# A change to a kernel

A Trainium2 kernel in raw Bass. Each change is traced through the code before it is run; then its result is given, and at the end why.

## The inputs

From the reference program:

~~~python
kernel_name = 'mk_gnn_preln_d4_gnn_r16_18b6f2'
~~~

The reference program's inputs, by name, type and shape:

~~~text
x: float32 [3125, 128]
src: int32 [100000]
dst: int32 [100000]
edge_attr_16: float32 [100000, 16]
edge_type_8: int32 [100000]
edge_weight: float32 [100000]
L0_gnn_W: float32 [128, 128]
L0_gnn_att_src: float32 [8, 16]
L0_gnn_att_dst: float32 [8, 16]
L0_gnn_bias: float32 [128]
L0_gnn_gamma: float32 [128]
L0_gnn_beta: float32 [128]
L1_gnn_comp1: float32 [8, 8]
L1_gnn_V1: float32 [8, 128, 128]
L1_gnn_bias1: float32 [128]
L1_gnn_comp2: float32 [8, 8]
L1_gnn_V2: float32 [8, 128, 128]
L1_gnn_bias2: float32 [128]
L2_gnn_Wq: float32 [128, 512]
L2_gnn_bq: float32 [512]
L2_gnn_Wk: float32 [128, 512]
L2_gnn_bk: float32 [512]
L2_gnn_Wv: float32 [128, 512]
L2_gnn_bv: float32 [512]
L2_gnn_Wskip: float32 [128, 128]
L2_gnn_bskip: float32 [128]
L2_gnn_Wbeta: float32 [384]
L2_gnn_gn_weight: float32 [128]
L2_gnn_gn_bias: float32 [128]
L2_gnn_gn_mean_scale: float32 [128]
L3_gnn_ee_w1: float32 [16, 128]
L3_gnn_ee_b1: float32 [128]
L3_gnn_ee_g1: float32 [128]
L3_gnn_ee_bb1: float32 [128]
L3_gnn_ee_w2: float32 [128, 128]
L3_gnn_ee_b2: float32 [128]
L3_gnn_mlp_w1: float32 [128, 128]
L3_gnn_mlp_b1: float32 [128]
L3_gnn_mlp_g1: float32 [128]
L3_gnn_mlp_bb1: float32 [128]
L3_gnn_mlp_w2: float32 [128, 128]
L3_gnn_mlp_b2: float32 [128]
L3_gnn_mlp_g2: float32 [128]
L3_gnn_mlp_bb2: float32 [128]
~~~

## The kernel

This version passes the check below. Parts that the changes do not touch are left out, as marked.

~~~python
from contextlib import ExitStack
import concourse.bass as bass
from concourse import mybir
F32 = mybir.dt.float32
I32 = mybir.dt.int32
ALU = mybir.AluOpType
ACT = mybir.ActivationFunctionType
AX_X = mybir.AxisListType.X
P = 128
N = 3125
E = 100000
D = 128
NT = -(-N // P)
NLAST = N - (NT - 1) * P
NP = NT * P
SUPER = 2 * P
ST = -(-E // SUPER)
SS = 416
K = 2 * SS
SETS = K // 8
NQ = 4
JB = 104
assert ST + NT - 1 <= SS and SS == 4 * JB and SETS % NQ == 0
BIG = 1.0e30
# ... lines 25 to 27 left out
NW = NT * D
ARENA = 30720
def build(nc, t, out):
    ctx = ExitStack()
    with ctx:
# ... lines 33 to 35 left out
        def sem(name):
            stage_sems.append(nc.alloc_semaphore(name=name))
            return stage_sems[-1]
        def end_stage():
            nc.clear_and_free_semaphores(stage_sems)
            stage_sems.clear()
            nc.all_engine_barrier()
# ... lines 43 to 46 left out
        HT = sb("HT", [P, NP])
        idx_src = sb("idx_src", [P, K], I32)
        idx_rel = sb("idx_rel", [P, K], I32)
        drel = sb("drel", [P, K])
        wgt = sb("wgt", [P, K])
        pen = sb("pen", [P, K])
        ntile = sb("ntile", [1, SS], I32)
        estep = sb("estep", [1, SS], I32)
        att = sb("att", [P, K * 8])
        ident = sb("ident", [P, P])
        ones = sb("ones", [P, P])
        lastmask = sb("lastmask", [P, P])
        iota_row = sb("iota_row", [P, P])
        pidx = sb("pidx", [P, 1])
        small = sb("small", [P, 192])
        A = sb("arena", [P, ARENA])
        PS = ctx.enter_context(nc.psum_tensor("PS", [P, 4096], F32))
        drel_rows = dram("drel_rows", [SS, SUPER])
        key_rows = dram("key_rows", [SS, SUPER])
        n_rows = dram("n_rows", [4, JB], I32)
        e_rows = dram("e_rows", [4, JB], I32)
        tab0 = dram("tab0", [NP, 136])
# ... lines 69 to 71 left out
        spill0 = dram("spill0", [SETS, P, 8 * 136])
# ... lines 73 to 80 left out
        EW = small[0:17, 0:D]
        def v3(ap, n=D):
            return ap.rearrange("p (t f) -> p t f", f=n)
        def bc_in(ap, n):
            return ap.unsqueeze(len(ap.shape)).to_broadcast(list(ap.shape) + [n])
        def bc_mid(ap, n):
            return ap.unsqueeze(1).to_broadcast([ap.shape[0], n, ap.shape[1]])
        def bcast_load(eng, dst, src):
            return eng.dma_start(dst, src.partition_broadcast(P))
        def load_tiles(eng, row, at, top):
            _, values = nc.values_load_multi_w_load_instructions(row[0:1, bass.ds(at, 4)], engines=[eng], min_val=0, max_val=top,
                skip_runtime_bounds_check_because="stage_setup clamps every tile number to 0..NT - 1 on chip")
            return values
        class Chain:
            def __init__(self, name, eng):
                self.sem, self.n, self.eng = sem(name), 0, eng
            def __call__(self, ins):
                self.n += 1
                ins.then_inc(self.sem, 1)
                self.eng.wait_ge(self.sem, self.n)
# ... lines 101 to 278 left out
                    def _(pe):
                        transpose_tiles(pe, H, s_h, s_t)
# ... lines 281 to 344 left out
        def after(i, q, n=1):
            return i + (q + n) // NQ, (q + n) % NQ, i * NQ + (q + n)
        def stage_scores(name, heads, table, width, node_tab, node_w, spill, aside=None):
# ... lines 348 to 365 left out
            with nc.Block() as block:
                @block.gpsimd
                def _(pool):
                    gather_sets(pool, name, table, idx_src, G, width, idx_now, full,
                                [(read_done, 1), (spilled, 16)])
# ... lines 371 to 401 left out
                    def load_dst(i, q, s):
                        sp.dma_start(DB[q % 2], rows[0:1, bass.ds(s * 1024, 1024)].to_broadcast([P, 1024])
                                     ).then_inc(db_full[q % 2], 16)
# ... lines 405 to 448 left out
                def _(dve):
# ... lines 450 to 456 left out
                    def onehots(i, q, s):
                        dve.wait_ge(db_full[q % 2], i * (8 * NQ) + (16 * (q // 2) + 16))
                        dve.wait_ge(mm_done, s + (1 - 2 + CR))
                        nc.vector.tensor_scalar(MT[q % 2], DB[q % 2], pidx[:, 0:1], None,
                                                ALU.is_equal).then_inc(mt_done, 1)
                    def step(i, q, s, more):
# ... lines 463 to 468 left out
                        if heads == 8:
                            dve.wait_ge(mm_done, s + 1 + CR)
                            p3 = PS[:, (q % 2) * 512:(q % 2) * 512 + 64].rearrange("p (k h) -> p k h", h=8)
                            a3 = t1.rearrange("p (k h) -> p k h", h=8)
# ... lines 473 to 510 left out
        def stage_softmax(name, heads):
            C = P // heads
            L = K * P // C
            XS, KEY, RST, SC = (A[:, i * 6656:i * 6656 + L] for i in range(4))
# ... lines 515 to 517 left out
            pq = A[:, 29216:29218]
            a3 = att[:, 0:K * heads].rearrange("p (k h) -> p k h", h=heads)
# ... lines 520 to 529 left out
            with nc.Block() as block:
# ... lines 531 to 597 left out
                def _(dve):
# ... lines 599 to 614 left out
                    cont, single, link, run = w
# ... lines 616 to 635 left out
        def stage_aggregate(name, acc, chunks, heads=0, spill=None, width=D, table=None, idx=None,
                            edge_w=None):
            W = sum(chunks)
            o = acc[1]
            ACC = A[:, acc[0]:acc[0] + NT * W]
            G = A[:, o:o + NQ * 8 * width]
            o += NQ * 8 * width
            M = [A[:, o + 1024 * i:o + 1024 * (i + 1)] for i in range(2)]
            o += 2048
            Y = [A[:, o + 8 * W * i:o + 8 * W * (i + 1)] for i in range(2)] if heads or edge_w is not None else None
# ... lines 646 to 652 left out
            RG = 4 if len(chunks) == 2 or edge_w is not None else 8
            full = [sem(f"{name}_g{q}") for q in range(NQ)]
            attr_full = [sem(f"{name}_at{q}") for q in range(NQ)]
            m_done, y_done, sum_done, add_done, z_done, r_done = (sem(name + x) for x in
# ... lines 657 to 662 left out
            with nc.Block() as block:
# ... lines 664 to 683 left out
                if heads:
                    @block.gpsimd
                    def _(pool):
                        pool.sem_inc(y_done, CR)
                        with pool.Fori(0, SETS // NQ) as i:
                            for q in range(NQ):
# ... lines 690 to 694 left out
                                p3 = att[:, bass.ds(s * (8 * heads), 8 * heads)].rearrange("p (k h) -> p k h", h=heads)
# ... lines 696 to 710 left out
                    def _(pool):
                        gather_sets(pool, name, table, idx, G, width, idx_now, full,
                                    [(sum_done, 4) if edge_w is None else (r_done, 1)])
# ... lines 714 to 751 left out
                def _(pe):
# ... lines 753 to 763 left out
                    def step(i, q, s, more):
# ... lines 765 to 775 left out
                        for u in range(4):
# ... lines 777 to 786 left out
                            ins.then_inc(sum_done, 1)
# ... lines 788 to 792 left out
                def _(dve):
                    ch = Chain(name + "_c0", dve)
                    ch(dve.memset(ACC, 0.0))
                    if edge_w is not None:
# ... lines 797 to 799 left out
                        dve.sem_inc(s_ones, 1)
                    dve.sem_inc(add_done, CR)
                    def prepare(i, q, s, load=lambda: None):
                        dve.wait_ge(sum_done, s * 4 + (4 - 8 + CR))
                        if heads:
                            nc.vector.tensor_tensor(v3(M[q % 2]), bc_mid(iota_row[:], 8),
                                                    bc_in(drel[:, bass.ds(s * 8, 8)], P), ALU.is_equal
                                                    ).then_inc(m_done, 1)
                        else:
# ... lines 809 to 815 left out
                            ins.then_inc(m_done, 1)
                        tiles = load()
                        return tiles
                    def add_up(q, s, tiles):
                        for u, n in enumerate(tiles):
                            ss = s * 4 + u
                            dve.wait_ge(sum_done, ss + 1 + CR)
                            if heads == 8:
                                dve.wait_ge(add_done, ss * 2 + CR)
                                a = ACC[:, bass.ds(n * W, W)]
# ... lines 826 to 828 left out
                            for v in range(2):
                                dve.wait_ge(add_done, ss * 2 + (v - 1 + CR))
                                lo, hi = ((0, W // 2), (W // 2, W))[v]
                                b = region(q * 4 + u, v if lead == 2 else 0) + (0 if lead == 2 else lo)
                                a = ACC[:, bass.ds(n * W + lo, hi - lo)]
                                nc.vector.tensor_tensor(a, a, PS[:, b:b + hi - lo], ALU.add).then_inc(add_done, 1)
                    def tiles_of(s):
                        return load_tiles(mybir.EngineType.DVE, ntile, s * 4, NT - 1)
                    def step(i, q, s, more):
                        if more:
                            tiles = prepare(*after(i, q), lambda: tiles_of(s))
                        else:
                            tiles = tiles_of(s)
                        add_up(q, s, tiles)
# ... lines 843 to 848 stand in the diff
            M = [att[:, 1024 * i:1024 * (i + 1)] for i in range(RM)]
            src, typ = HT[:, 0:2 * ST].bitcast(I32), HT[:, 2 * ST:4 * ST].bitcast(I32)
            pos = HT[0:1, 2368:2368 + SS].bitcast(I32)
            zeros = A[:, 30208:30720]
            full = [sem(f"{name}_g{q}") for q in range(RG)]
            s_ix, s_rows, s_pos = sem(name + "_ix"), sem(name + "_rows"), sem(name + "_pos")
            m_done, sum_done, s_zero = sem(name + "_m"), sem(name + "_s"), sem(name + "_z")
            with nc.Block() as block:
                @block.sync
                def _(sp):
# ... lines 859 to 861 left out
                    if aside:
                        aside.loads(sp)
                        aside.slots(sp)
                        aside.stores(sp)
                if aside:
                    @block.scalar
                    def _(act):
                        aside.scalar(act)
                @block.gpsimd
                def _(pool):
                    pool.wait_ge(s_rows, 1)
                    for g in range(GROUPS_N):
                        if g >= RG:
                            pool.wait_ge(sum_done, g - RG + 7)
                        for c in range(8 * g, min(8 * g + 8, 2 * ST)):
                            o = (c % (8 * RG)) * D
                            pool.indirect_dma_start(
                                out=G[:, o:o + D], out_offset=None, in_=table,
                                in_offset=bass.IndirectOffsetOnAxis(ap=src[:, c:c + 1], axis=0)
                            ).then_inc(full[g % RG], 16)
                @block.vector
                def _(dve):
# ... lines 884 to 887 left out
                    else:
                        dve.wait_ge(s_ix, 16)
                        dve.sem_inc(s_rows, 1)
                    dve.tensor_scalar(pos, estep[:], 4 * RG - 1, None, ALU.bitwise_and).then_inc(s_pos, 1)
                    dve.memset(zeros, 0.0).then_inc(s_zero, 1)
                    for s in range(SETS):
# ... lines 894 to 896 left out
                        if s >= RM:
                            dve.wait_ge(sum_done, s - RM + 1)
# ... lines 899 to 906 left out
                        ins.then_inc(m_done, 1)
                @block.tensor
                def _(pe):
                    parts = aside.tensor(pe) if aside else {}
                    pe.wait_ge(s_zero, 1)
# ... lines 912 to 914 left out
                    for s in range(SETS):
                        if s in parts:
                            parts[s]()
                        tiles = load_tiles(mybir.EngineType.PE, ntile, s * 4, NT - 1)
# ... lines 919 to 931 left out
        def bn_vector(dve, ch, Z, gamma, beta, v, mean_scale=None, by_group=None):
# ... lines 933 to 951 left out
            for a, b in GROUPS:
                z = v3(Z[:, a * D:b * D])
                dve.tensor_tensor(z, z, bc_mid(beta, b - a), ALU.add).then_inc(by_group, 1)
        def bn_sems(name):
            return tuple(sem(f"{name}_bn{x}") for x in ("z", "cen", "sq", "sum", "var", "std"))
# ... lines 957 to 967 left out
        def stage_gat_table():
            s_w, s_mm, s_ev, s_st, s_tab = sem("g0_w"), sem("g0_mm"), sem("g0_ev"), sem("g0_st"), sem("g0_tab")
            ad = A[:, 0:NT * 8]
# ... lines 971 to 973 left out
            with nc.Block() as block:
                @block.sync
                def _(sp):
                    sp.dma_start(w, t["L0_gnn_W"]).then_inc(s_w, 16)
                    bcast_load(sp, asb, t["L0_gnn_att_src"].rearrange("h c -> (h c)")).then_inc(s_w, 16)
                    bcast_load(sp, adb, t["L0_gnn_att_dst"].rearrange("h c -> (h c)")).then_inc(s_w, 16)
                    sp.wait_ge(s_st, 1)
                    sp.dma_start(tab0.rearrange("(t p) f -> p t f", p=P), tab).then_inc(s_tab, 16)
                    sp.wait_ge(s_tab, 16)
                @block.tensor
                def _(pe):
                    pe.wait_ge(s_w, 48)
                    project_tiles(pe, HT, w, s_mm)
                @block.scalar
                def _(act):
                    for g in range(7):
                        a, b = 4 * g, min(4 * g + 4, NT)
                        act.wait_ge(s_mm, g + 1)
                        nc.scalar.copy(tab[:, a:b, 0:D], v3(PS[:, a * D:b * D])).then_inc(s_ev, 1)
                @block.vector
                def _(dve):
                    ch = Chain("g0_c", dve)
                    dve.wait_ge(s_w, 48)
                    dve.wait_ge(s_ev, 7)
                    ch(dve.tensor_tensor(v3(tmp), tab[:, :, 0:D], bc_mid(adb, NT), ALU.mult))
                    ch(dve.tensor_reduce(ad.rearrange("p (t h) -> p t h", h=8),
                                         tmp.rearrange("p (t h c) -> p t h c", t=NT, c=16), AX_X, ALU.add))
                    ch(dve.tensor_tensor(v3(tmp), tab[:, :, 0:D], bc_mid(asb, NT), ALU.mult))
# ... lines 1002 to 1016 stand in the diff
                    bcast_load(sp, bias, t["L0_gnn_bias"]).then_inc(s_w, 16)
                    bcast_load(sp, gam, t["L0_gnn_gamma"]).then_inc(s_w, 16)
                    bcast_load(sp, bet, t["L0_gnn_beta"]).then_inc(s_w, 16)
                @block.vector
# ... lines 1021 to 1030 stand in the diff
                        z = v3(Z[:, a * D:b * D])
                        dve.tensor_tensor(z, z, bc_mid(bias, b - a), ALU.add).then_inc(bn[0], 1)
                    ch(dve.tensor_tensor(X[:], X[:], H[:], ALU.add))
                    dve.wait_ge(bn[0], len(GROUPS))
                    bn_vector(dve, ch, Z, gam, bet, (mean, var, std, bn))
                    ch(dve.scalar_tensor_tensor(X[:], Z, 0.0, X[:], ALU.max, ALU.add))
                @block.tensor
                def _(pe):
                    bn_tensor(pe, Z, SQ, bn)
                @block.scalar
                def _(act):
                    bn_scalar(act, Z, SQ, var, std, bn)
        def stage_rel_table(name, i, base):
            s_w, s_mm, s_ea, s_ev = (sem(name + x) for x in ("_w", "_mm", "_ea", "_ev"))
            s_out = [sem(f"{name}_o{i}") for i in range(4)]
            wr = A[:, base:base + 1024]
            tb = [A[:, base + 1024 * (i + 1):base + 1024 * (i + 2)] for i in range(4)]
            tab3 = tab_rel.rearrange("(t p r) o -> t p (r o)", p=P, r=R_REL)
            with nc.Block() as block:
# ... lines 1050 to 1059 left out
                def _(dve):
                    for a in range(NT):
                        dve.wait_ge(s_mm, a + 1)
                        if a >= 4:
                            dve.wait_ge(s_out[a % 4], 16 * (a // 4))
                        b = (a % 4) * 1024
                        dve.tensor_copy(tb[a % 4][:, 0:512], PS[:, b:b + 512]).then_inc(s_ev, 1)
                @block.scalar
                def _(act):
                    for a in range(NT):
                        act.wait_ge(s_mm, a + 1)
                        if a >= 4:
                            act.wait_ge(s_out[a % 4], 16 * (a // 4))
                        b = (a % 4) * 1024 + 512
                        nc.scalar.copy(tb[a % 4][:, 512:1024], PS[:, b:b + 512]).then_inc(s_ea, 1)
# ... lines 1075 to 1086 left out
        def stage_rel_end(name, bias_ap):
            s_w, s_h, s_t = sem(name + "_w"), sem(name + "_h"), sem(name + "_t")
            bias = A[:, ARENA - D:ARENA]
            with nc.Block() as block:
                @block.sync
                def _(sp):
                    bcast_load(sp, bias, bias_ap).then_inc(s_w, 16)
                @block.vector
                def _(dve):
                    ch = Chain(name + "_c", dve)
                    dve.wait_ge(s_w, 16)
                    ch(dve.tensor_tensor(v3(H[:]), v3(PS[:, 0:NW]), bc_mid(bias, NT), ALU.add))
                    dve.tensor_scalar(H[:], H[:], 0.0, None, ALU.max).then_inc(s_h, 7)
                @block.tensor
                def _(pe):
                    transpose_tiles(pe, H, s_h, s_t)
                @block.scalar
                def _(act):
                    for g in range(7):
                        a, b = 512 * g, min(512 * g + 512, NP)
                        act.wait_ge(s_t, g + 1)
                        nc.scalar.copy(HT[:, a:b], PS[:, a:b])
        def stage_edge_sum(name, ACC, bias_ap, base):
            s_w, s_b, s_t, s_te, s_mm, s_me, s_o = (
                sem(name + x) for x in ("_w", "_b", "_t", "_te", "_mm", "_me", "_o"))
            a3 = ACC.rearrange("p (t f) -> p t f", f=257)
            FT, S = (A[:, base + NW * i:base + NW * (i + 1)] for i in range(2))
            o = base + 2 * NW
            w2, b2, bias = (A[:, o + D * i:o + D * (i + 1)] for i in range(3))
# ... lines 1116 to 1118 left out
                def _(sp):
                    sp.dma_start(w2, t["L3_gnn_ee_w2"]).then_inc(s_w, 16)
                    bcast_load(sp, b2, t["L3_gnn_ee_b2"]).then_inc(s_w, 16)
                    bcast_load(sp, bias, bias_ap).then_inc(s_w, 16)
                    sp.wait_ge(s_me, 7)
                    sp.dma_start(edge_sum, S).then_inc(s_o, 16)
                    sp.wait_ge(s_o, 16)
# ... lines 1126 to 1147 left out
                def _(act):
                    for g, (lo, hi) in enumerate(GROUPS):
                        act.wait_ge(s_t, g + 1)
                        b = (g % 4) * 512
                        nc.scalar.copy(FT[:, lo * P:hi * P], PS[:, b:b + (hi - lo) * P]).then_inc(s_te, 1)
# ... lines 1153 to 1174 left out
                def _(sp):
                    sp.dma_start(wq, t["L2_gnn_Wq"]).then_inc(s_w, 16)
                    sp.dma_start(wkt, t["wkb_t"]).then_inc(s_w, 16)
                    sp.dma_start(bq, t["bq_t"]).then_inc(s_w, 16)
                    sp.dma_start(tab_x.rearrange("(t p) f -> p t f", p=P), v3(H[:])).then_inc(s_tab, 16)
                    sp.wait_ge(s_tab, 16)
# ... lines 1181 to 1214 left out
                def _(act):
                    for a in range(NT):
                        act.wait_ge(s_u, a + 1)
                        o = 1024 + (a % 2) * 1024
                        nc.scalar.activation(U[:, a * 516:(a + 1) * 516].rearrange("p (c f) -> p c f", c=2),
                                             PS[:, o:o + 1024].rearrange("p (c f) -> p c f", c=2)[:, :, 0:258],
                                             ACT.Copy, scale=float(D) ** -0.5).then_inc(s_ue, 1)
            return U
        def stage_transformer_end(ACC):
# ... lines 1224 to 1235 left out
            rd, ra = A[:, o:o + 100], A[:, o + 100:o + 200]
# ... lines 1237 to 1304 left out
                def _(pool):
                    for c in range(NT):
                        pool.wait_ge(s_tm, 2 * c + 2)
                        sk = SK[:, c * D:(c + 1) * D]
                        nc.gpsimd.tensor_tensor(sk, sk, OUT[:, c * D:(c + 1) * D], ALU.subtract).then_inc(s_pk, 1)
# ... lines 1310 to 1365 left out
        class RelationWeights:
# ... lines 1367 to 1372 left out
            def loads(self, sp):
                for i in range(2):
                    sp.dma_start(self.v[i].rearrange("i (b o) -> i b o", b=R_REL),
                                 t[f"L1_gnn_V{i + 1}"].rearrange("b i o -> i b o")).then_inc(self.s_wl, 16)
                    bcast_load(sp, self.cb[i], t[f"L1_gnn_comp{i + 1}"].rearrange("r b -> (r b)")).then_inc(self.s_wl, 16)
            def stores(self, sp):
                for i in range(2):
                    sp.wait_ge(self.s_wr, i + 1)
                    sp.dma_start(rel_w[i], self.wr[i]).then_inc(self.s_ws, 16)
                sp.wait_ge(self.s_ws, 32)
# ... lines 1383 to 1400 left out
        class EdgeStatistics:
# ... lines 1402 to 1419 left out
            def loads(self, sp):
                sp.dma_start(self.at, t["attr"].rearrange("(p q) f -> p (q f)", p=EP)).then_inc(self.s_ld, 16)
                sp.dma_start(self.w1, t["L3_gnn_ee_w1"]).then_inc(self.s_ld, 16)
                for d, n in ((self.g1, "g1"), (self.bb1, "bb1"), (self.b1, "b1")):
                    sp.dma_start(d, t["L3_gnn_ee_" + n].partition_broadcast(17)).then_inc(self.s_ld, 16)
            def slots(self, sp):
# ... lines 1426 to 1430 left out
            def stores(self, sp):
                sp.wait_ge(self.s_sl, 16 * 4 * SETS)
                sp.wait_ge(self.s_row, 1)
                sp.dma_start(small[16:17, 0:D], self.row).then_inc(self.s_row2, 16)
                sp.wait_ge(self.s_row2, 16)
# ... lines 1436 to 1463 left out
            def vector(self, dve):
                ch = Chain("e_c", dve)
                mean, std, row, cov = self.mean, self.std, self.row, self.cov
                def masks():
# ... lines 1468 to 1478 left out
                def centre():
# ... lines 1480 to 1484 left out
                    a3 = self.at.rearrange("p (q f) -> p q f", f=16)
                    dve.tensor_tensor(a3, a3, bc_mid(mean[0:EP, :], EQ), ALU.subtract).then_inc(self.s_cen, 1)
                def fold():
# ... lines 1488 to 1504 left out
                    dve.tensor_tensor(row, row, self.bb1[0:1, :], ALU.add).then_inc(self.s_row, 1)
                return {2: masks, 8: centre, 16: fold}
        def stage_gin_layer(name, Z, w_ap, vecs, last):
            s_w, s_h, s_t, s_te, s_mm, s_out, s_st = (sem(name + x) for x in ("_w", "_h", "_t", "_te", "_mm", "_out", "_st"))
# ... lines 1509 to 1513 left out
            with nc.Block() as block:
                @block.sync
                def _(sp):
# ... lines 1517 to 1519 left out
                    if last:
                        rows = node_view(out, True)
                        for i, (lo, hi) in enumerate(((0, 12), (12, NT - 1))):
                            sp.wait_ge(s_out, i + 1)
                            sp.dma_start(rows[:, lo:hi, :], v3(Z[:, lo * D:hi * D])).then_inc(s_st, 16)
                        sp.dma_start(node_view(out, False), Z[0:NLAST, (NT - 1) * D:NW]).then_inc(s_st, 16)
                        sp.wait_ge(s_st, 48)
                @block.tensor
                def _(pe):
                    pe.wait_ge(s_w, 64)
                    transpose_tiles(pe, Z, s_h, s_t)
                    project_tiles(pe, HT, w, s_mm, s_te)
                    bn_tensor(pe, Z, SQ, bn)
                @block.scalar
                def _(act):
                    for g in range(7):
                        lo, hi = 512 * g, min(512 * g + 512, NP)
                        act.wait_ge(s_t, g + 1)
                        nc.scalar.copy(HT[:, lo:hi], PS[:, lo:hi]).then_inc(s_te, 1)
                    bn_scalar(act, Z, SQ, var, std, bn)
                @block.vector
                def _(dve):
                    ch = Chain(name + "_c", dve)
                    for lo, hi in GROUPS:
                        if last:
                            dve.sem_inc(s_h, 1)
                        else:
                            c = slice(lo * D, hi * D)
# ... lines 1548 to 1550 left out
                    for g, (lo, hi) in enumerate(GROUPS):
                        dve.wait_ge(s_mm, g + 1)
                        c = slice(lo * D, hi * D)
                        dve.tensor_tensor(v3(Z[:, c]), v3(PS[:, c]), bc_mid(b, hi - lo), ALU.add).then_inc(bn[0], 1)
                    dve.wait_ge(bn[0], len(GROUPS))
                    bn_vector(dve, ch, Z, gam, bet, (mean, var, std, bn))
                    if last:
                        half = 12 * D
                        dve.scalar_tensor_tensor(Z[:, 0:half], Z[:, 0:half], 0.0, X[:, 0:half], ALU.max, ALU.add
                                                 ).then_inc(s_out, 1)
                        dve.scalar_tensor_tensor(Z[:, half:NW], Z[:, half:NW], 0.0, X[:, half:NW], ALU.max, ALU.add
                                                 ).then_inc(s_out, 1)
                    else:
                        ch(dve.tensor_scalar(Z, Z, 0.0, None, ALU.max))
        stage_setup()
        end_stage()
        stage_norm("n0")
# ... lines 1568 to 1580 stand in the diff
        stage_rel_table("r1", 0, 16384)
        end_stage()
        stage_sum("s1", tab_rel, True, aside=EdgeStatistics())
        end_stage()
        stage_rel_end("b1", t["L1_gnn_bias1"])
        end_stage()
        stage_rel_table("r2", 1, 16384)
        end_stage()
        ACC = stage_aggregate("s2", (0, NT * 257), [257], table=tab_rel, idx=idx_rel, edge_w=EW)
        end_stage()
        stage_edge_sum("b2", ACC, t["L1_gnn_bias2"], 8192)
        end_stage()
        stage_norm("n2")
        end_stage()
        U = stage_queries()
        end_stage()
        stage_scores("a2", 4, tab_x, 129, U, 516, spill2)
        end_stage()
        stage_softmax("x2", 4)
        end_stage()
        ACC = stage_aggregate("s3", (0, NT * 516), [258, 258], heads=4, spill=spill2, width=129)
        end_stage()
# ... lines 1603 to 1608 left out
        ACC = A[:, 0:NW]
# ... lines 1610 to 1613 left out
def kernel(x, src, dst, edge_attr_16, edge_type_8, edge_weight, **weights):
# ... lines 1615 to 1620 left out
    def rows(a, fill):
# ... lines 1622 to 1645 left out
~~~

## The check

Each version is built for the chip and then run in the instruction-level simulator with its race detector on. The run must end, and the outputs must be finite and agree with the reference within bounds. A version can fail by a data race, a semaphore race, a deadlock, NaN or inf, wrong values, a read of memory that it has not written, or a refusal by the build. The simulator fills memory that was never written with NaN and refuses most reads of bytes that still belong to an earlier tile.

## Change 1, to the kernel above

~~~diff
--- before.py
+++ after.py
@@ -843,6 +843,310 @@
                     prepare(0, 0, 0)
                     each_set(dve, step)
             return ACC
+        def stage_gat(ad, aside):
+            LAG, RG = 8, 16
+            CH = SETS // 4
+            DEN = 3200
+            B7 = PS[:, 3584:4096]
+            G = A[:, 256:256 + RG * 1088]
+            o = 256 + RG * 1088
+            DB = [A[:, o + 1024 * i:o + 1024 * (i + 1)] for i in range(2)]
+            MT = [A[:, o + 2048 + 1024 * i:o + 3072 + 1024 * i] for i in range(2)]
+            M = [A[:, o + 4096 + 1024 * i:o + 5120 + 1024 * i] for i in range(2)]
+            assert o + 6144 <= 24576
+            Y = [att[:, 1024 * i:1024 * (i + 1)] for i in range(2)]
+            E = [att[:, 2048 + 256 * i:2304 + 256 * i] for i in range(2)]
+            EX = [att[:, 2560 + 256 * i:2816 + 256 * i] for i in range(2)]
+            XS, SC, DX = (att[:, 3072 + 256 * i:3328 + 256 * i] for i in range(3))
+            RST = att[:, 3840:4097]
+            KEY = [att[:, 4104 + 128 * i:4232 + 128 * i] for i in range(2)]
+            FM, LM = att[:, 4360:4488], att[:, 4488:4616]
+            pq, f8 = att[:, 4616:4620], att[:, 4624:4632]
+            e1 = att[:, 4640:4704]
+            zeros = att[:, 4704:5216]
+            o = 5216
+            T33, L33, R33 = (att[0:2, o + 136 * i:o + 136 * i + 132] for i in range(3))
+            o += 408
+            F32_, LB, RB, PV, QV = (att[0:2, o + 128 * i:o + 128 * (i + 1)] for i in range(5))
+            o += 640
+            OH, BD = att[0:2, o:o + 128], att[0:2, o + 128:o + 136]
+            mx, dd, fx = (att[0:2, o + 136 + 4 * i:o + 140 + 4 * i] for i in range(3))
+            delta = att[0:2, o + 148:o + 150]
+            r0 = att[0:2, o + 152:o + 152 + CH]
+            assert o + 200 <= 6656
+            kf, kl, cont = (HT[0:2, K * i:K * (i + 1)] for i in range(3))
+            link, back = A[0:2, 28800:28800 + K], A[0:2, 29632:29632 + K]
+            full = [sem(f"f_g{q}") for q in range(RG)]
+            s_db = [sem(f"f_db{q}") for q in range(2)]
+            s_kd = [sem(f"f_kd{q}") for q in range(2)]
+            (mt_done, s_ab, mm_done, read_done, e_done, t1_done, x_done, mask_done, f_done, t2_done, r_done, d_ready,
+             fx_done, pq_ready, t3_done, p_done, d_done, t4_done, ex_done, scale_done, m_done, y_done, sum_done,
+             s_zero, s_row, s_lk) = (sem("f_" + x) for x in (
+                 "mt", "ab", "mm", "rd", "e", "t1", "x", "mask", "f", "t2", "r", "dr", "fx", "pr", "t3", "p", "d", "t4",
+                 "ex", "sc", "m", "y", "sum", "z", "row", "lk"))
+            rows = drel_rows.rearrange("j e -> (j e)").unsqueeze(0)
+            slots = key_rows.rearrange("j (g e) -> (j g) e", g=2)
+            def flag(c):
+                return kf[:, 32 * c:32 * c + 1]
+            def step_of(s):
+                return (s // 4 - 1, s % 4) if 4 <= s < SETS + 4 else (None, None)
+            with nc.Block() as block:
+                @block.sync
+                def _(sp):
+                    def load_dst(s):
+                        sp.dma_start(DB[s % 2], rows[0:1, s * 1024:(s + 1) * 1024].to_broadcast([P, 1024])
+                                     ).then_inc(s_db[s % 2], 16)
+                    def load_key(c):
+                        for h in range(4):
+                            sp.dma_start(KEY[c % 2][32 * h:32 * h + 32, :], slots[32 * c:32 * c + 32, :]
+                                         ).then_inc(s_kd[c % 2], 16)
+                    load_dst(0)
+                    load_dst(1)
+                    sp.dma_start(kf, slots[:, 0:1].rearrange("c o -> o c").to_broadcast([2, K]),
+                                 allow_slow_non_contiguous=True).then_inc(s_row, 16)
+                    sp.dma_start(kl, slots[:, P - 1:P].rearrange("c o -> o c").to_broadcast([2, K]),
+                                 allow_slow_non_contiguous=True).then_inc(s_row, 16)
+                    sp.dma_start(r0, drel_rows.rearrange("(c j) e -> c (j e)", j=16)[:, 0:1].rearrange("c o -> o c")
+                                 .to_broadcast([2, CH]), allow_slow_non_contiguous=True).then_inc(s_row, 16)
+                    load_key(0)
+                    load_key(1)
+                    aside.loads(sp)
+                    for s in range(2, SETS):
+                        sp.wait_ge(mt_done, s - 1)
+                        load_dst(s)
+                        if s % 4 == 3 and 2 <= s // 4 < CH:
+                            sp.wait_ge(d_done, s // 4 - 1)
+                            load_key(s // 4)
+                    aside.stores(sp)
+                @block.gpsimd
+                def _(pool):
+                    for s in range(SETS):
+                        if s >= RG:
+                            pool.wait_ge(y_done, s - RG + 1)
+                        for k in range(8):
+                            o = ((s % RG) * 8 + k) * 136
+                            pool.indirect_dma_start(
+                                out=G[:, o:o + 136], out_offset=None, in_=tab0,
+                                in_offset=bass.IndirectOffsetOnAxis(ap=idx_src[:, 8 * s + k:8 * s + k + 1], axis=0)
+                            ).then_inc(full[s % RG], 16)
+                @block.scalar
+                def _(act):
+                    def onehots(s):
+                        act.wait_ge(s_db[s % 2], 16 * (s // 2 + 1))
+                        if s >= 2:
+                            act.wait_ge(mm_done, s - 1)
+                        nc.scalar.activation(MT[s % 2], DB[s % 2], ACT.Abs, bias=pidx[:, 0:1], scale=-1.0
+                                             ).then_inc(s_ab, 1)
+                        act.wait_ge(s_ab, s + 1)
+                        nc.scalar.activation(MT[s % 2], MT[s % 2], ACT.Relu, bias=ones[:, 0:1], scale=-1.0
+                                             ).then_inc(mt_done, 1)
+                    onehots(0)
+                    for s in range(SETS + 4):
+                        if s + 1 < SETS:
+                            onehots(s + 1)
+                        c, b = step_of(s)
+                        if b == 0:
+                            act.wait_ge(t1_done, c + 1)
+                            if c:
+                                act.wait_ge(d_done, c)
+                            nc.scalar.copy(XS, B7[:, 128:384]).then_inc(x_done, 1)
+                        elif b == 2:
+                            act.wait_ge(d_ready, c + 1)
+                            nc.scalar.activation(fx, dd, ACT.Exp, scale=flag(c)).then_inc(fx_done, 1)
+                        elif b == 3:
+                            act.wait_ge(t4_done, c + 1)
+                            if c >= 2:
+                                act.wait_ge(sum_done, 4 * (c - 1))
+                                act.wait_ge(y_done, 4 * (c - 1))
+                            nc.scalar.activation(EX[c % 2], B7[:, 128:384], ACT.Exp).then_inc(ex_done, 1)
+                @block.vector
+                def _(dve):
+                    ch = Chain("f_c", dve)
+                    relation = aside.vector(dve)
+                    dve.memset(zeros, 0.0).then_inc(s_zero, 1)
+                    def flags():
+                        dve.wait_ge(s_row, 48)
+                        ch(dve.memset(cont[:, 0:1], -BIG))
+                        ch(dve.tensor_tensor(cont[:, 1:K], kf[:, 1:K], kl[:, 0:K - 1], ALU.not_equal))
+                        ch(dve.tensor_scalar(cont[:, 1:K], cont[:, 1:K], -BIG, None, ALU.mult))
+                        ch(dve.tensor_tensor(kl, kf, kl, ALU.not_equal))
+                        ch(dve.tensor_scalar(kl, kl, -BIG, None, ALU.mult))
+                        ch(dve.tensor_tensor(back[:, 0:K - 1], cont[:, 1:K], kl[:, 0:K - 1], ALU.add))
+                        ch(dve.memset(back.rearrange("p (c j) -> p c j", j=32)[:, :, 31:32], -BIG))
+                        ch(dve.tensor_tensor(link, cont, kl, ALU.add))
+                        ch(dve.tensor_scalar(kf, cont, -1.0, None, ALU.is_ge))
+                        dve.memset(RST[:, 0:1], -BIG)
+                        dve.memset(RST[:, 128:129], -BIG)
+                        dve.memset(RST[:, 256:257], -BIG)
+                        dve.memset(T33, -BIG)
+                        dve.memset(R33, -BIG)
+                        dve.memset(L33, -BIG)
+                        dve.memset(QV, -BIG)
+                        ch(dve.tensor_copy(delta, ident[0:2, 0:2]))
+                    def masks(c):
+                        k = KEY[c % 2]
+                        dve.wait_ge(s_kd[c % 2], 64 * (c // 2 + 1))
+                        r = RST[:, 0:256].rearrange("p (g e) -> p g e", g=2)[:, :, 1:P]
+                        ch(dve.tensor_tensor(r, bc_mid(k[:, 1:P], 2), bc_mid(k[:, 0:P - 1], 2), ALU.not_equal))
+                        dve.tensor_scalar(FM, k, k[:, 0:1], -BIG, ALU.not_equal, ALU.mult)
+                        dve.tensor_scalar(LM, k, k[:, P - 1:P], -BIG, ALU.not_equal, ALU.mult)
+                        ch(dve.tensor_scalar(r, r, -BIG, None, ALU.mult))
+                        dve.sem_inc(mask_done, 1)
+                    def scans(c):
+                        dve.wait_ge(x_done, c + 1)
+                        ch(dve.tensor_tensor_scan(SC, RST[:, 0:256], XS, -BIG, ALU.add, ALU.max))
+                        dve.tensor_tensor_scan(SC[:, ::-1], RST[:, 1:257][:, ::-1], SC[:, ::-1], -BIG, ALU.add, ALU.max
+                                               ).then_inc(f_done, 1)
+                    def chain(c):
+                        sl = slice(32 * c, 32 * c + 32)
+                        t3, r3, l3 = (a.rearrange("p (h j) -> p h j", j=33) for a in (T33, R33, L33))
+                        f3, b3, rb3, p3, q3 = (a.rearrange("p (h j) -> p h j", j=32) for a in (F32_, LB, RB, PV, QV))
+                        dve.tensor_copy(t3[:, :, 0:1], r3[:, :, 32:33])
+                        dve.tensor_copy(l3[:, :, 1:33], bc_mid(link[:, sl], 4))
+                        dve.tensor_copy(b3, bc_mid(back[:, sl], 4))
+                        dve.tensor_scalar(OH, iota_row[0:2, :], r0[:, c:c + 1], None, ALU.is_equal)
+                        dve.wait_ge(t2_done, c + 1)
+                        dve.tensor_copy(t3[:, :, 1:33], B7[0:2, 256:384].rearrange("p (h j) -> p h j", j=32))
+                        ch(dve.tensor_copy(F32_, B7[0:2, 128:256]))
+                        dve.sem_inc(r_done, 1)
+                        dve.tensor_tensor_scan(R33, L33, T33, -BIG, ALU.add, ALU.max)
+                        ch(dve.tensor_tensor_scan(RB[:, ::-1], LB[:, ::-1], F32_[:, ::-1], -BIG, ALU.add, ALU.max))
+                        ch(dve.tensor_tensor(p3, r3[:, :, 0:32], bc_mid(cont[:, sl], 4), ALU.add))
+                        dve.tensor_tensor(q3[:, :, 0:31], rb3[:, :, 1:32], bc_mid(cont[:, 32 * c + 1:32 * c + 32], 4),
+                                          ALU.add)
+                        ch(dve.tensor_tensor(mx, rb3[:, :, 0], p3[:, :, 0], ALU.max))
+                        dve.tensor_tensor(dd, t3[:, :, 0], mx, ALU.subtract).then_inc(d_ready, 1)
+                        dve.wait_ge(fx_done, c + 1)
+                        dve.scalar_tensor_tensor(BD.rearrange("p (g h) -> p g h", g=2), bc_mid(fx, 2), -1.0,
+                                                 bc_in(delta, 4), ALU.add, ALU.mult).then_inc(pq_ready, 1)
+                    def maxima(c):
+                        dve.wait_ge(t3_done, c + 1)
+                        dve.tensor_copy(f8, B7[:, 136:144])
+                        ch(dve.tensor_copy(pq, B7[:, 128:132]))
+                        dve.sem_inc(p_done, 1)
+                        g = [SC[:, 128 * i:128 * (i + 1)] for i in range(2)]
+                        dve.scalar_tensor_tensor(g[0], FM, pq[:, 0:1], g[0], ALU.add, ALU.max)
+                        ch(dve.scalar_tensor_tensor(g[1], FM, pq[:, 1:2], g[1], ALU.add, ALU.max))
+                        dve.scalar_tensor_tensor(g[0], LM, pq[:, 2:3], g[0], ALU.add, ALU.max)
+                        ch(dve.scalar_tensor_tensor(g[1], LM, pq[:, 3:4], g[1], ALU.add, ALU.max))
+                        if c:
+                            dve.wait_ge(t4_done, c)
+                        dve.tensor_tensor(DX, XS, SC, ALU.subtract).then_inc(d_done, 1)
+                    def rescale(c):
+                        n = dve.value_load(ntile[0:1, 16 * c:16 * c + 1], min_val=0, max_val=NT - 1)
+                        dve.wait_ge(sum_done, 4 * c)
+                        a = PS[:, bass.ds(n * D, D)].rearrange("p (h c) -> p h c", c=16)
+                        d = PS[:, bass.ds(n * 8 + DEN, 8)]
+                        dve.scalar_tensor_tensor(d, f8, 1.0, d, ALU.add, ALU.mult)
+                        ch(dve.scalar_tensor_tensor(a, bc_in(f8, 16), 1.0, a, ALU.add, ALU.mult))
+                        dve.sem_inc(scale_done, 1)
+                    def weigh(s):
+                        if s >= 2:
+                            dve.wait_ge(sum_done, s - 1)
+                        dve.tensor_tensor(v3(M[s % 2]), bc_mid(iota_row[:], 8), bc_in(drel[:, 8 * s:8 * s + 8], P),
+                                          ALU.is_equal).then_inc(m_done, 1)
+                        c, q = s // 4, s % 4
+                        dve.wait_ge(ex_done, c + 1)
+                        dve.wait_ge(full[s % RG], 128 * (s // RG + 1))
+                        w = EX[c % 2].rearrange("p (h j) -> p j h", j=32)[:, 8 * q:8 * q + 8, :]
+                        g = G[:, (s % RG) * 1088:(s % RG + 1) * 1088].rearrange("p (k f) -> p k f", f=136)
+                        dve.tensor_tensor(Y[s % 2].rearrange("p (k h c) -> p k h c", k=8, h=8),
+                                          g[:, :, 0:D].rearrange("p k (h c) -> p k h c", h=8), bc_in(w, 16), ALU.mult
+                                          ).then_inc(y_done, 1)
+                    def scores(s):
+                        c, q = s // 4, s % 4
+                        if c >= 2:
+                            dve.wait_ge(t1_done, c - 1)
+                        dve.wait_ge(full[s % RG], 128 * (s // RG + 1))
+                        dve.wait_ge(mm_done, s + 1)
+                        g = G[:, (s % RG) * 1088:(s % RG + 1) * 1088].rearrange("p (k f) -> p k f", f=136)
+                        e3 = e1.rearrange("p (k h) -> p k h", h=8)
+                        dve.tensor_tensor(e3, B7[:, 0:64].rearrange("p (k h) -> p k h", h=8), g[:, :, D:D + 8], ALU.add
+                                          ).then_inc(read_done, 1)
+                        dve.wait_ge(read_done, s + 1)
+                        dve.scalar_tensor_tensor(
+                            E[c % 2].rearrange("p (h j) -> p j h", j=32)[:, 8 * q:8 * q + 8, :], e3, 0.2, e3,
+                            ALU.mult, ALU.max).then_inc(e_done, 1)
+                    for s in range(SETS + LAG):
+                        if s == 3:
+                            flags()
+                        c, b = step_of(s)
+                        if s >= LAG and s % 4 == 0:
+                            rescale((s - LAG) // 4)
+                        if b is not None:
+                            (masks, scans, chain, maxima)[b](c)
+                        if s >= LAG:
+                            weigh(s - LAG)
+                        if s < SETS:
+                            scores(s)
+                        if s in (20, 40, 60, 80):
+                            relation[s // 20 - 1]()
+                @block.tensor
+                def _(pe):
+                    pe.wait_ge(s_zero, 1)
+                    for b in range(7):
+                        nc.tensor.matmul(PS[:, b * 512:(b + 1) * 512], ident[:], zeros, start=True, stop=True)
+                    def score_products(s):
+                        tiles = load_tiles(mybir.EngineType.PE, ntile, s * 4, NT - 1)
+                        pe.wait_ge(mt_done, s + 1)
+                        c, b = step_of(s - 1)
+                        if b is not None:
+                            pe.wait_ge((x_done, r_done, p_done, ex_done)[b], c + 1)
+                        for k in range(8):
+                            ins = nc.tensor.matmul(B7[:, k * 8:k * 8 + 8], MT[s % 2][:, k * P:(k + 1) * P],
+                                                   ad[:, bass.ds(tiles[k // 2] * 8, 8)], start=True, stop=True)
+                        ins.then_inc(mm_done, 1)
+                    def softmax_step(s):
+                        c, b = step_of(s)
+                        if s < SETS:
+                            pe.wait_ge(read_done, s + 1)
+                        elif b:
+                            pe.wait_ge((x_done, r_done, p_done)[b - 1], c + 1)
+                        if b == 0:
+                            pe.wait_ge(e_done, 4 * c + 4)
+                            for g in range(2):
+                                ins = nc.tensor.transpose(B7[:, 128 + 128 * g:256 + 128 * g],
+                                                          E[c % 2][:, 128 * g:128 * (g + 1)], ident[:])
+                            ins.then_inc(t1_done, 1)
+                        elif b == 1:
+                            pe.wait_ge(f_done, c + 1)
+                            s3 = SC.rearrange("p (g e) -> p g e", g=2)
+                            nc.tensor.transpose(B7[0:2, 128:256], s3[:, :, 0], ident[:])
+                            nc.tensor.transpose(B7[0:2, 256:384], s3[:, :, P - 1], ident[:]).then_inc(t2_done, 1)
+                        elif b == 2:
+                            pe.wait_ge(pq_ready, c + 1)
+                            nc.tensor.transpose(B7[:, 128:130], PV, ident[0:2, 0:2])
+                            nc.tensor.transpose(B7[:, 130:132], QV, ident[0:2, 0:2])
+                            nc.tensor.matmul(B7[:, 136:144], OH, BD, start=True, stop=True).then_inc(t3_done, 1)
+                        else:
+                            pe.wait_ge(d_done, c + 1)
+                            for g in range(2):
+                                ins = nc.tensor.transpose(B7[:, 128 + 128 * g:256 + 128 * g],
+                                                          DX[:, 128 * g:128 * (g + 1)], ident[:])
+                            ins.then_inc(t4_done, 1)
+                    def sums(s, tiles, half):
+                        c, q = s // 4, s % 4
+                        for k in range(4 * half, 4 * half + 4):
+                            n, m = tiles[k // 2], M[s % 2][:, k * P:(k + 1) * P]
+                            w = EX[c % 2].rearrange("p (h j) -> p j h", j=32)[:, 8 * q + k, :]
+                            nc.tensor.matmul(PS[:, bass.ds(n * D, D)], m, Y[s % 2][:, k * P:(k + 1) * P],
+                                             start=False, stop=True, skip_group_check=True)
+                            ins = nc.tensor.matmul(PS[:, bass.ds(n * 8 + DEN, 8)], m, w,
+                                                   start=False, stop=True, skip_group_check=True)
+                        if half:
+                            ins.then_inc(sum_done, 1)
+                    for s in range(SETS + LAG):
+                        if s < SETS:
+                            score_products(s)
+                        if s >= LAG:
+                            tiles = load_tiles(mybir.EngineType.PE, ntile, (s - LAG) * 4, NT - 1)
+                            pe.wait_ge(scale_done, (s - LAG) // 4 + 1)
+                            pe.wait_ge(y_done, s - LAG + 1)
+                            sums(s - LAG, tiles, 0)
+                        if step_of(s)[1] is not None:
+                            softmax_step(s)
+                        if s >= LAG:
+                            sums(s - LAG, tiles, 1)
         def stage_sum(name, table, rel, aside=None):
             RG, RM, GROUPS_N = 16, 4, -(-ST // 4)
             G = A[:, 0:RG * 1024]
@@ -1002,15 +1306,14 @@
                     dve.tensor_reduce(tab[:, :, D:D + 8], tmp.rearrange("p (t h c) -> p t h c", t=NT, c=16), AX_X,
                                       ALU.add).then_inc(s_st, 1)
             return ad
-        def stage_gat_end(ACC):
+        def stage_gat_end():
             s_w = sem("g1_w")
             bn = bn_sems("g1")
-            base = NT * 136
+            base = 0
             Z, SQ = A[:, base:base + NW], A[:, base + NW:base + 2 * NW]
             rd = A[:, base + 2 * NW:base + 2 * NW + NT * 8]
             o = base + 2 * NW + 256
             bias, gam, bet, mean, var, std = (A[:, o + D * i:o + D * (i + 1)] for i in range(6))
-            a3 = ACC.rearrange("p (t f) -> p t f", f=136)
             with nc.Block() as block:
                 @block.sync
                 def _(sp):
@@ -1021,10 +1324,10 @@
                 def _(dve):
                     ch = Chain("g1_c", dve)
                     r3 = rd.rearrange("p (t h) -> p t h", h=8)
-                    ch(dve.tensor_scalar(r3, a3[:, :, D:D + 8], 1e-16, None, ALU.add))
+                    ch(dve.tensor_scalar(rd, PS[:, 3200:3200 + NT * 8], 1e-16, None, ALU.add))
                     ch(dve.reciprocal(rd, rd))
                     ch(dve.tensor_tensor(Z.rearrange("p (t h c) -> p t h c", t=NT, c=16),
-                                         a3[:, :, 0:D].rearrange("p t (h c) -> p t h c", c=16), bc_in(r3, 16),
+                                         PS[:, 0:NW].rearrange("p (t h c) -> p t h c", t=NT, c=16), bc_in(r3, 16),
                                          ALU.mult))
                     dve.wait_ge(s_w, 48)
                     for a, b in GROUPS:
@@ -1568,13 +1871,9 @@
         end_stage()
         ad = stage_gat_table()
         end_stage()
-        stage_scores("a0", 8, tab0, 136, ad, 8, spill0, aside=RelationWeights(24576))
-        end_stage()
-        stage_softmax("x0", 8)
-        end_stage()
-        ACC = stage_aggregate("s0", (0, NT * 136), [136], heads=8, spill=spill0, width=136)
-        end_stage()
-        stage_gat_end(ACC)
+        stage_gat(ad, RelationWeights(24576))
+        end_stage()
+        stage_gat_end()
         end_stage()
         stage_norm("n1")
         end_stage()
~~~

### Trace

1. The diff in order.
 - Hunk 1 adds `stage_gat`: accumulators in PSUM banks 0 to 6, scratch bank 7 (`B7 = PS[:, 3584:4096]`), buffers in the arena, `att` and `HT`, and about 47 semaphores on five queues.
 - Hunk 2 drops the `ACC` parameter of `stage_gat_end` and sets `base = 0`.
 - Hunk 3 reads the denominators from `PS[:, 3200:3400]` and the sums from `PS[:, 0:NW]`.
 - Hunk 4 replaces the scores, softmax and aggregate stages by `stage_gat(ad, RelationWeights(24576))`.

2. Space in hunk 1. `ad` holds A 0..200. `G` is 256..17664, and `DB`, `MT` and `M` end at 23808, under the asserted 24576. `link` and `back` take 28800..30464 of 30720. In `att`, `r0` ends at 6416 + 26 = 6442 of 6656. `kf`, `kl` and `cont` end at 2496 of 3200 columns. The extent of `RelationWeights` above 24576 is on lines left out. The printed ranges do not overlap.

3. Accumulators. Tile 24 occupies 3072..3200 and the denominators 3200..3400, both in bank 6 (3072..3584). Do the `start=False` matmuls find defined bits? The loop over b in 0..6 multiplies by `zeros` with `start=True` on whole banks, so data is 0 and bits are set. The Trainium skill's PSUM page states that VectorE writes leave those bits alone, so `rescale` does not disturb them. Closed.

4. `rescale` against `sums`. DVE at s=8 runs `rescale(0)` with `sum_done >= 0`. PE at s=8 waits `scale_done >= 1` and `y_done >= 1`. At s=12, `rescale(1)` waits `sum_done >= 4`, meaning sets 0..3 finished, and PE waits `scale_done >= 2` before set 4. The last is s=108: `rescale(25)` waits 100. Zeroing precedes `rescale(0)`, since DVE waited `mm_done` in `scores(0)`, later on PE. Banks 0 to 6 alternate properly.

5. Gathers. `pool.wait_ge(y_done, s - RG + 1)` for s=16 is 1, so slot 0 is refilled after `weigh(0)`. `full[0]` goes 128, then 256, and both `scores` and `weigh` wait the whole total. `load_dst(2)` waits `mt_done >= 1`, after Abs has read `DB[0]`. `load_key(2)` waits `d_done >= 1`, after `masks(0)` and `maxima(0)`. Each holds.

6. Deadlock, middle chunk c=1 (s=8..11). At s=9 DVE `scans(1)` waits `x_done >= 2` from ACT iteration 8, which needs `t1_done` from PE `softmax_step(8)`, which needs `read_done >= 9` from DVE `scores(8)`. At s=10 `chain(1)` waits `t2_done >= 2` (PE iteration 9) and `fx_done >= 2` (ACT iteration 10, after `d_ready`). Before `d_ready`, ACT needs only `mm_done >= 10`, from PE iteration 9. At s=11 `maxima(1)` needs `t3_done` from PE iteration 10. No cycle appears.

7. Bank 7, steady state. Scores always go to the same columns: `B7[:, k * 8:k * 8 + 8]`, 0..63, with no alternation by s. What keeps set s+1 from overwriting set s before DVE reads it? `softmax_step(s)` contains `pe.wait_ge(read_done, s + 1)`, and the following `score_products(s + 1)` waits one of `x_done, r_done, p_done, ex_done`. For s=8 this is `read_done >= 9` and then `x_done >= 2`. Ordered.

8. Bank 7, the tail. At s=104 there is no `score_products`, and b=0 skips both branches. Could the transposes of chunk 25 overwrite columns 128..383 while ACT still takes Exp of chunk 24? PE first waits `y_done >= 97`; `weigh(96)` waited `ex_done >= 25`, which is chunk 24's Exp. That wait closes it. s=105..107 wait `x_done`, `r_done` and `p_done`.

9. Bank 7, the first trips. `step_of(s)` gives `(None, None)` for s < 4, and the PE loop has `if step_of(s)[1] is not None: softmax_step(s)`. So no `softmax_step` runs for s=0..3, and its `read_done` wait goes with it. In `score_products`, `c, b = step_of(s - 1)` gives b None for s=0..4, so that wait is absent too. What does PE wait for at s=1? Only `mt_done >= 2`.

10. Can `mt_done >= 2` imply that DVE has read set 0? `onehots(1)` on ACT waits `s_db[1]` and `s_ab`; with s=1 it has no `mm_done` wait. `onehots(2)` waits `mm_done >= 1`, a PE count, not a DVE one. SP's `load_dst` waits `mt_done`. None of these passes through `read_done`. `s_zero` comes from DVE once, before any score. The `load_tiles` register loads read `ntile` only.

11. So set 0's products reach `mm_done` 1, DVE `scores(0)` may then read `B7[:, 0:64]`, but also waits `full[0] >= 128` for eight gathers. PE meanwhile writes set 1's products into the same columns, and sets 2, 3 and 4 likewise. DVE's `mm_done >= 1` is a lower bound and does not hold PE back. `MT[0]` and `MT[1]` are guarded by `mm_done`, so ACT does not block this either. Nothing orders the read against these writes; the skill's PSUM page treats a TensorE write and a VectorE read in one bank and quadrant as a collision the chip does not arbitrate. The first ordered pair is set 3 to 4's successor: at s=4 `read_done >= 5` arrives, after set 4 was already written.

12. Hunks 2 to 4. `Z`, `SQ` and `rd` from base 0 fit in the arena, the PSUM reads follow the stage's barrier, and each instruction has one PSUM tensor input. Nothing new fails there.

13. Weighing: spaces, accumulators, gathers and cycles close. The missing read-back ordering on `B7[:, 0:64]` for sets 0 to 3 is present on every schedule as an unordered pair, and stale or overwritten scores would only follow from it. The forecast is that the race detector reports a PE write against a DVE read in bank 7.

Verdict before the run: it fails with a data race (chance of passing: 5 in 100).

### Result

The version failed with a data race.

~~~text
PsumBankConflict: PSUM bank conflict (core 0): DVE READ(PS) and the earlier PE WRITE(PS) both use PSUM bank 7, partitions 0-31, and nothing orders them: the earlier instruction is PE instruction #106 and engine DVE is only synchronized with PE instructions through #98.
Prior Instruction I-7482 :  PE Matmult out=[dt.float32@PS_set+3640:[[4096, 128], [1, 8]]] in=[dt.float32@arena_set:R[PE_tmp_7479][[30720, 128], [1, 8]], dt.float32@arena_set+21632:[[30720, 128], [1, 128]]] start_tensor_calc=True stop_tensor_calc=True tile_size=(128, 128) tile_position=(0, 0)  update:S[f_mm]++1
Current Instruction I-4186 : DVE TensorTensor wait:S[f_mm]>=1 out=[dt.float32@att_set+4640:[[6656, 128], [1, 64]]] in=[dt.float32@PS_set+3584:[[4096, 128], [1, 64]], dt.float32@arena_set+384:[[30720, 128], [136, 8], [1, 8]]] op=AluOpType.add  update:S[f_rd]++1
~~~

## Trying a fix

Steps 9 to 11 found this. PE #106 is set 1's k=7 product, at 3584 + 56 = 3640 from `MT[1]`. DVE waits `f_mm` >= 1, hence PE #98, and reads set 0. `score_products` needs its own `read_done` wait, since `softmax_step` skips s=0..3.

~~~diff
--- before.py
+++ after.py
@@ -1088,4 +1088,6 @@
                         nc.tensor.matmul(PS[:, b * 512:(b + 1) * 512], ident[:], zeros, start=True, stop=True)
                     def score_products(s):
+                        if s:
+                            pe.wait_ge(read_done, s)
                         tiles = load_tiles(mybir.EngineType.PE, ntile, s * 4, NT - 1)
                         pe.wait_ge(mt_done, s + 1)
~~~

Set s now starts its products only after DVE has read set s - 1, so sets 1 to 4 are ordered and later trips repeat a wait already made. `scores(s - 1)` needs only `mm_done >= s`, gathers and earlier steps, so no cycle arises. Space and semaphore totals stay. The main risk is a second fault, in the values of the softmax chain or in the left-out `RelationWeights`, that the early stop hid. Chance of passing: 80 in 100.

The patched version failed with a data race.

~~~text
RaceCondition: Single-core race (core 0)
WRITE(att) without proper synchronization with prior op READ(att) which is DVE instruction #72, but this WRITE is only synchronized with DVE instructions through #71.
Prior Instruction I-4188 : DVE TensorScalarPtr wait:S[f_rd]>=1 out=[dt.float32@att_set+2048:[[6656, 128], [1, 8], [32, 8]]] in=[dt.float32@att_set+4640:[[6656, 128], [1, 64]], 0.2, dt.float32@att_set+4640:[[6656, 128], [1, 64]]] op0=AluOpType.mult reverse0=False op1=AluOpType.max reverse1=False apply_transpose=False is_tensor_scalar_addr=False is_scalar_tensor_tensor=True is_tensor_tensor_scan=False negate_second_output=False  update:S[f_e]++1
[cut]
~~~

### A second try, on top of the first

The first fault is gone; another that it hid now shows. The prior operation I-4188, DVE #72, is `scores(0)`'s `scalar_tensor_tensor`: it reads `e1` at att+4640, writes `E[0]` at 2048 and raises `f_e`. The WRITE's own line is cut, but the printed writer of `e1` is the `tensor_tensor` of `scores`, here for set 1. The `read_done` wait covers that first instruction of set 0, #71, and none of the waits before set 1's write covers #72. Change 1's single `e1` reused by every set set this off. The write needs DVE's own completion of the last reader: `e_done` at s, already raised there once per set. A second `e1` would only move the reuse. Other reused DVE buffers have a chain, `read_done` or cross-engine wait between uses.

~~~diff
--- before.py
+++ after.py
@@ -1058,4 +1058,6 @@
                         if c >= 2:
                             dve.wait_ge(t1_done, c - 1)
+                        if s:
+                            dve.wait_ge(e_done, s)
                         dve.wait_ge(full[s % RG], 128 * (s // RG + 1))
                         dve.wait_ge(mm_done, s + 1)
~~~

Before set s overwrites `e1`, `e_done` >= s shows that all s earlier readers have finished. DVE issued them itself after waits already met, so no cycle is added, and no space or semaphore is taken. Reuse in `masks`, `scans`, `chain`, `maxima`, `rescale` and `weigh` recounts as covered, the tail included. The risk left is wrong values in later chunks, or a hazard in the left-out relation steps. Chance of passing: 80 in 100.

The patched version passed the check.

The run bears out both waits together; the first hunk alone did not pass, the second was not run alone, and the patched version was not run on a chip. The first hunk removes the unordered bank 7 pair. The second gives the check the order that it asks for on `e1`: set s's first write now waits for set s - 1's `scalar_tensor_tensor`. "A second `e1` would only move the reuse" is false: `scores(s - 1)` waits `read_done >= s`, which covers set s - 2's reader of the buffer that set s would reuse.

## Why change 1 failed

Two rules decide the case. Two engines need an order on one PSUM bank and quadrant; this comes from the first message and the Trainium skill's PSUM page. In the check, a compute instruction also may not write a buffer again while its last reader, even one on the same engine, is covered by neither a wait nor an explicit drain; this comes from the second message, where a wait on the instruction before that reader is one short. The writer's own line is cut there; that it is the next set's write of `e1` is read from the code, and the run that passed with the `e_done` wait bears it out.

Before the change, `stage_scores` read its scores at `(q % 2) * 512`, so successive sets used two banks; the waits on its PE side are left out.

A chip could be harmed by the first fault: that page gives `PSUM_COLLISION` and wrong reads for overlap, and a late read returns set 1's products. For `e1` the runs show only that the check asks for the wait. The chip was not run.

The trace in hindsight. The forecast was right. Steps 9 to 11 decided it: they found the missing `read_done` wait for the first sets and named the PE write against the DVE read of `B7[:, 0:64]`, the pair in the message.

Step 6 is false in "ACT needs only `mm_done >= 10`": `onehots(11)` also waits `s_db[1]` for 16 * (11 // 2 + 1) = 96 and `s_ab` for 12. The 96 needs `load_dst(11)`, which SP issues after `mt_done >= 10`, so no cycle follows.

Step 11 misnames the first ordered pair as "set 3 to 4's successor": with `read_done >= 5` at s=4, the first write held behind the preceding set's read is set 5's, behind the read of set 4.

Step 2 left the extent of `RelationWeights` open because its lines are left out; the patched version passed with them unchanged. The trace did not look at the reuse of `e1` from set to set, which was a second fault. The first run stopped before it, and the first try brought it to light.

To carry over. When a software-pipelined loop reuses one PSUM region and its read-back wait sits inside a conditional step, list the first iterations that skip the step and check what else holds the writer back. Then do the same for each scratch buffer: find its last reader and the wait or explicit drain that covers that reader; this check asks for one when the reader is on the same engine too.
